# A change to a kernel

A Trainium2 kernel in raw Bass for eight cores. Each change is traced through the code before it is run; then its result is given, and at the end why.

## The inputs

From the reference program:

~~~python
kernel_name = 'mk_xattn_seq_d4_seqx_r8_eb9bf3'
~~~

The reference program's inputs, by name, type and shape, before any split over the cores:

~~~text
x: float32 [8, 100, 256]
ctx_1024: float32 [8, 1444, 128]
pos_1xS: int32 [1, 100]
mask_BxS2_bk0: bool [8, 1444]
mask_BxS_ik0: int32 [8, 100]
L0_xattn_ln_q_g: float32 [256]
L0_xattn_ln_q_b: float32 [256]
L0_xattn_Wq: float32 [256, 1024]
L0_xattn_Wkv: float32 [128, 2048]
L0_xattn_Wo: float32 [1024, 256]
L0_xattn_attn_gate: float32 [1]
L0_xattn_ln_ff_g: float32 [256]
L0_xattn_ln_ff_b: float32 [256]
L0_xattn_W1: float32 [256, 1024]
L0_xattn_W2: float32 [1024, 256]
L0_xattn_ff_gate: float32 [1]
L1_xattn_ln_in_w: float32 [256]
L1_xattn_ln_post_attn_w: float32 [256]
L1_xattn_ln_post_cross_w: float32 [256]
L1_xattn_v_qkv: float32 [256, 768]
L1_xattn_l_qkv: float32 [256, 768]
L1_xattn_v_dense: float32 [256, 256]
L1_xattn_l_dense: float32 [256, 256]
L1_xattn_cq_w: float32 [256, 128]
L1_xattn_ckv_w: float32 [128, 256]
L1_xattn_cdense_w: float32 [128, 256]
L1_xattn_v_gate: float32 [256, 688]
L1_xattn_v_up: float32 [256, 688]
L1_xattn_v_down: float32 [688, 256]
L1_xattn_l_gate: float32 [256, 688]
L1_xattn_l_up: float32 [256, 688]
L1_xattn_l_down: float32 [688, 256]
L2_xattn_W_mem: float32 [256, 128]
L2_xattn_W_gate: float32 [256, 512]
L2_xattn_b_gate: float32 [256]
L2_xattn_norm_w: float32 [256]
L3_xattn_W_mem: float32 [256, 128]
L3_xattn_W_gate: float32 [256, 512]
L3_xattn_b_gate: float32 [256]
L3_xattn_norm_w: float32 [256]
~~~

## The kernel

This version passes the check below. Parts that the changes do not touch are left out, as marked.

~~~python
import numpy as np
import concourse.bass as bass
from concourse import mybir
from contextlib import ExitStack
FP32 = mybir.dt.float32
FP32R = mybir.dt.float32r
U8 = mybir.dt.uint8
I32 = mybir.dt.int32
ALU = mybir.AluOpType
ACT = mybir.ActivationFunctionType
AX = mybir.AxisListType
CORES = 8
P = 128
S, D = 100, 256
C = D // P
SK, DM = 1444, 128
HEADS = 16
DH0 = 64
F0 = HEADS * DH0
M0 = F0 // P
HD1, CHD1 = 16, 8
FF1 = 688
FC1 = -(-FF1 // P)
BIG = 3.0e38
CAUSAL = 1.0e30
FMAX = 3.4e38
CHUNKS, FULL = 12, 10
TAIL = (SK - FULL * P) // 2
assert FULL * P + 2 * TAIL == SK
PIECES = [(0, 512), (512, 1024), (1024, SK)]
NP = len(PIECES)
def chunk_rows(c):
    return P if c < FULL else TAIL
def chunk_start(c):
    return c * P if c < FULL else FULL * P + (c - FULL) * TAIL
BLOCKS = [(P, 0, 4), (P, 4, 8), (P, 8, FULL), (TAIL, FULL, CHUNKS)]
UNITS0 = [[P] * 4, [P] * 3, [P] * 3, [P, P, HEADS * S - 12 * P]]
QUADS = 4
ROUNDS = HEADS // QUADS
HQ = P // QUADS
EARLY = (3, 2, 9)
RING = 3
FILL0 = (-1, -1, -1, 0, 1, 3, 5, 6, 7)
TILES1 = ROUNDS * CHUNKS
CVW = 2 * HQ - 2 * CHD1
# ... lines 46 to 49 left out
REST_SLOT = 2 * QUADS - 1
MAX_ROW = 3 * CHD1
# ... lines 52 to 56 left out
QP = 4
GU = [[0, 1, 2], [3, 4], [5]]
VEC = {n: k for k, n in enumerate(
    ["ln_q_g", "ln_q_b", "ln_ff_g", "ln_ff_b", "ln_in", "ln_cross", "ln_post", "n2", "n3", "b2", "b3"])}
SIGNS = 2 * len(VEC)
NVEC = SIGNS + 3 + ROUNDS
VAR_BANK = [1, 1, 1, 1, 7, 4, 4]
TOKEN_COL = {2: 0, 5: 1}
def build_layers(nc, ins, out):
    ctx = ExitStack()
    with ctx:
        def sb(name, shape, dt=FP32):
            return ctx.enter_context(nc.sbuf_tensor(name, shape, dt))
        def sem(name):
            return ctx.enter_context(nc.semaphore(name))
        x = sb("x", [P, C, S])
        xc = sb("xc", [P, C, S])
        xn = sb("xn", [P, C, S])
        xe = sb("xe", [P, 2, C, S])
        rstd = sb("rstd", [P, S])
        mean0 = sb("mean0", [P, S])
        wo_mean = sb("wo_mean", [P, M0])
        rtok = sb("rtok", [P, 2])
        lm = sb("lm", [P, S])
        vm = sb("vm", [P, S])
        cossin = sb("cossin", [P, 2, S])
        vec = sb("vec", [P, NVEC])
        ident = sb("ident", [P, P])
        avg = sb("avg", [P, P])
# ... lines 86 to 88 left out
        eps5 = sb("eps5", [P, 1])
        eps6 = sb("eps6", [P, 1])
        warm = sb("warm", [P, 16])
        tgate = sb("tgate", [P, 2])
        negmin3 = sb("negmin3", [P, 8, NP])
        negmax = sb("negmax", [P, 8])
        den = sb("den", [P, 8])
        den3 = sb("den3", [P, NP])
        rdn = sb("rdn", [P, 8])
        rec16 = sb("rec16", [P, 2, HEADS])
        diag = sb("diag", [P, 4, P])
        rbc = sb("rbc", [P, 512])
        big8 = sb("big8", [P, M0, S])
        rawT = sb("rawT", [P, SK])
# ... lines 103 to 105 left out
        bias = sb("bias", [P, SK])
        qr = sb("qr", [P, 2, HEADS * S], FP32R)
        pt = sb("pt", [P, RING, 2, 512], FP32R)
        ptm = sb("ptm", [P, RING * QUADS * S])
# ... lines 110 to 118 left out
        wmemT = sb("wmemT", [P, 2, D])
        wgate = sb("wgate", [P, 2, 4, D])
        ps = ctx.enter_context(nc.psum_tensor("ps", [P, 8, 512], FP32))
# ... lines 122 to 174 left out
        probs = wide[0:S, 1, :]
        qm = flat[:, 0:S]
        oT = flat[:, 100:200]
        gate = flat[:, 400:600].rearrange("p (c t) -> p c t", c=C)
        fused = flat[:, 600:800].rearrange("p (c t) -> p c t", c=C)
        def vcol(name, c):
            return vec[:, 2 * VEC[name] + c:2 * VEC[name] + c + 1]
        token_of = vec[0:S, SIGNS:SIGNS + 1]
        q_lo_rows, q_sign = (vec[:, SIGNS + n:SIGNS + n + 1] for n in range(1, 3))
        def round_rows(r):
            return vec[:, SIGNS + 3 + r:SIGNS + 4 + r]
# ... lines 186 to 189 left out
        mean_mm, centred, squared, var_mm = sem("mean_mm"), sem("centred"), sem("squared"), sem("var_mm")
        std_ok, norm_step, norm_ok = sem("std_ok"), sem("norm_step"), sem("norm_ok")
        tok_std, tok_ok, gfold = sem("tok_std"), sem("tok_ok"), sem("gfold")
        gates_ok, q0_odd, pos_ok, cossin_mm, cossin_ok, vm_ok = (
            sem(n) for n in ("gates_ok", "q0_odd", "pos_ok", "cossin_mm", "cossin_ok", "vm_ok"))
        DENSE = ["q0", "o0", "f1", "f2", "qk", "rt", "vt", "d1", "cq", "cd", "gu", "dn",
                 "qm2", "qm3", "mc2", "mc3", "g2", "g3"]
        mm = {n: sem(f"{n}_mm") for n in DENSE}
        ev = {n: sem(f"{n}_ev") for n in DENSE if n not in ("o0", "rt", "cq", "gu", "mc2", "mc3")}
        xe_l = sem("xe_l")
        ATT = ["q_mm", "q_hi", "q_lo", "t_hi", "t_lo", "n_hi", "n_lo", "bias", "s_mm", "s_neg", "nmax", "p_exp", "rden",
# ... lines 201 to 205 left out
        rope, kbd_ok, kbd_p, sa_s, sa_x, sa_den, sa_e, sa_t, sa_pt, sa_pv, sa_rec, sa_rb = (
            sem(n) for n in ("rope", "kbd_ok", "kbd_p", "sa_s", "sa_x", "sa_den", "sa_e", "sa_t", "sa_pt", "sa_pv",
                             "sa_rec", "sa_rb"))
        wo_sums = sem("wo_sums")
        sa_made, fold_mm, fold_ok = sem("sa_made"), sem("fold_mm"), sem("fold_ok")
        gu_silu, gu_h, gu_v = sem("gu_silu"), sem("gu_h"), sem("gu_v")
        AM = {l: {n: sem(f"a{l}_{n}") for n in ["s_mm", "nmax", "p_exp", "rden", "t_mm", "pt_a", "pt_v",
                                                "pv_mm", "rb_mm", "rb_sb", "o_ev"]} for l in (2, 3)}
        fuse = sem("fuse")
        stored = sem("stored")
        def wait(eng, s, n):
            if n > 0:
                eng.wait_ge(s, n)
        def unit_index(g, u):
            return sum(len(x_) for x_ in UNITS0[:g]) + u
        def unit_col(g, u):
            return P * unit_index(g, u)
        def slot0(g, u):
            return 4 * (g % 2) + u
        def plan0(k):
            if k == 0:
                pieces = [(1, u, j) for u in range(len(UNITS0[1])) for j in range(NP)]
                return list(zip(FILL0, pieces))
            if k == len(UNITS0) - 1:
                return []
            pieces = [(k + 1, u, j) for u in range(len(UNITS0[k + 1])) for j in range(NP)]
            n = len(pieces)
            return [(m * 8 // n, it) for m, it in enumerate(pieces)]
        EXPS = [4, 8, 9, 10]
        EXP_LAG = 1
        C0_STEP = 6
        RDEN0, RB0, COSSIN = 1, 8, 4
        def piece1(n):
            return *ROWS1[n // NP], n % NP
        def slot1(n):
            r, u = ROWS1[n // NP]
            return REST_SLOT if r is None else QUADS * (r % 2) + u
        def bank1(t):
            return 3 + t % RING if t < WIDE1 else (3 + t - WIDE1) % (2 * RING)
        STEPS1 = TILES1 // STEP1
        def pieces_by(t):
            return min(PIECES1, AHEAD1 + t + 1 + min(1, max(t, 0) // 4))
        def pieces1(t):
            return range(pieces_by(t - 1), pieces_by(t))
        NEG_STEP = {}
# ... lines 251 to 255 left out
        def _(sp):
            def ld(dst, src, s):
                sp.dma_start(dst, src).then_inc(load[s], 16)
# ... lines 259 to 293 left out
            def stack(r, n, part):
                for g in range(QUADS):
                    row, of = HQ * g + n * CHD1, HQ * g + r * CHD1
                    ld(kst[row:row + CHD1, r, :].bitcast(FP32), part[of:of + CHD1, :].bitcast(FP32), f"kst{r}")
            sp.wait_ge(k_one, 1)
            sp.wait_ge(k_hi, NP)
            stack(0, 0, khi)
            stack(0, 2, khi)
            sp.wait_ge(k_fin, NP)
            stack(0, 1, klo)
            for r in range(1, ROUNDS):
# ... lines 305 to 312 left out
            for e in range(2):
                ld(wdown[:, e, 0:FC1 - 1, :],
                   ins["down"][e, 0:(FC1 - 1) * P, :].rearrange("(c p) n -> p c n", p=P), "down")
                ld(wdown[0:FF1 % P, e, FC1 - 1, :], ins["down"][e, (FC1 - 1) * P:FF1, :], "down")
            sp.wait_ge(norm_ok, 2 * 4)
            sp.dma_start(out, x[:, :, :]).then_inc(stored, 16)
            sp.wait_ge(stored, 16)
        @block.tensor
        def _(pe):
            def mean():
                pe.wait_ge(load["x"], 16)
                pe.wait_ge(consts, 1)
                for c in range(C):
                    last = pe.matmul(ps[:, 0, 0:S], avg[:, :], x[:, c, :], start=c == 0, stop=c == C - 1)
                last.then_inc(mean_mm, 1)
            def var(n):
                pe.wait_ge(squared, n + 1)
                for c in range(C):
                    last = pe.matmul(ps[:, VAR_BANK[n], 0:S], avg[:, :], xn[:, c, :], start=c == 0, stop=c == C - 1)
                if n in TOKEN_COL:
                    for c in range(C):
                        last = pe.matmul(ps[0:S, VAR_BANK[n], P:P + 1], xn[:, c, :], avg[:, 0:1],
                                         start=c == 0, stop=c == C - 1)
                last.then_inc(var_mm, 1)
            def dense(dst, ops):
                for n, (w, v) in enumerate(ops):
                    last = pe.matmul(dst, w, v, start=n == 0, stop=n == len(ops) - 1)
                return last
            def k_piece(j):
                k0, k1 = PIECES[j]
                if j == 0:
                    pe.wait_ge(load["l1att"], 64)
                    pe.wait_ge(A0["s_neg"], NP * 13)
                pe.matmul(ps[:, j, 0:k1 - k0], wck[:, :], rawT[:, k0:k1], start=True, stop=True).then_inc(k_mm, 1)
            def cv_tile(t):
                if t == 2:
                    pe.wait_ge(fold_ok, 1)
                for c in range(4 * t, 4 * t + 4):
                    last = pe.matmul(ps[0:chunk_rows(c), 6 + t % 2, (c % 4) * DM:(c % 4 + 1) * DM],
                                     rawT[:, chunk_start(c):chunk_start(c) + chunk_rows(c)], wcv[:, :],
                                     start=True, stop=True)
                last.then_inc(cv_mm, 1)
            def keep_warm(n, bank):
                for _ in range(n):
                    pe.matmul(ps[:, bank, :], qlo[:, 0:P], qlo[:, 0:512], start=True, stop=True)
            def start_clock(n):
                for _ in range(n):
                    pe.matmul(ps[:, 7, 0:P], avg[:, :], ones[:, :], start=True, stop=True)
# ... lines 361 to 365 left out
            start_clock(EARLY[2])
            pe.wait_ge(norm_ok, 2)
            pe.wait_ge(load["wq"], 16)
            for m in range(M0):
# ... lines 370 to 374 left out
            for xq in range(QP):
                if xq % 2 == 0:
                    pe.wait_ge(ev["q0"], xq // 2 + 1)
                    pe.wait_ge(q0_odd, xq // 2 + 1)
                for i in range(2):
# ... lines 380 to 397 left out
            def t0_tile(k, c):
                tt = k * CHUNKS + c
                if c == 0:
                    pe.wait_ge(a["p_exp"], unit_index(k, len(UNITS0[k]) - 1) + 1)
                wait(pe, a["pt_lo"], tt - RING + 1)
                for u in range(len(UNITS0[k])):
                    last = pe.transpose(ps[0:chunk_rows(c), 3 + tt % RING, u * P:(u + 1) * P],
                                        wide[:, slot0(k, u), chunk_start(c):chunk_start(c) + chunk_rows(c)],
                                        ident[:, :])
                last.then_inc(a["t_mm"], 1)
            def pv0_tile(k, c):
                tt, kr, w = k * CHUNKS + c, chunk_rows(c), sum(UNITS0[k])
                for n, block_ in enumerate(BLOCKS):
                    if k == 0 and c == block_[1]:
                        pe.wait_ge(a["n_lo"], n + 1)
                if c == 0:
                    wait(pe, a["o_ev"], k)
                pe.wait_ge(a["pt_lo"], tt + 1)
                for i, (lh, rh) in enumerate([(nhi, pthi), (nhi, ptlo), (nlo, pthi)]):
                    last = pe.matmul(ps[:, 6, 0:w], lh[0:kr, c, :], rh[0:kr, tt % RING, 0:w],
                                     start=c == 0 and i == 0, stop=c == CHUNKS - 1 and i == 2)
                last.then_inc(a["pv_mm"], 1)
            def rb0(k):
                s = slot0(k, 0)
                pe.wait_ge(a["rden"], k + 1)
                wait(pe, a["rb_sb"], k)
                if k == 0:
                    pe.wait_ge(cossin_ok, 1)
                for u, rows in enumerate(UNITS0[k]):
                    last = pe.transpose(ps[:, 7, u * P:u * P + rows],
                                        rdn[0:rows, s + u:s + u + 1].to_broadcast([rows, P]), ident[0:rows, 0:rows])
                last.then_inc(a["rb_mm"], 1)
            def c0_heads(ns):
                for h in ns:
                    r, p_ = DH0 * (h % 2), h // 2
                    last = pe.matmul(ps[r:r + DH0, p_ // 4, (p_ % 4) * S:(p_ % 4 + 1) * S],
                                     wv0[:, h * DH0:(h + 1) * DH0], outT[:, h * S:(h + 1) * S], start=True, stop=True)
                return last
# ... lines 436 to 466 left out
            def o0_rows(first, end):
                for m in range(C):
                    for p_ in range(first, end):
                        last = pe.matmul(ps[:, 4 + m, 0:S], wo[:, p_, m * P:(m + 1) * P], big8[:, p_, :],
                                         start=p_ == 0, stop=p_ == M0 - 1)
                return last
# ... lines 473 to 503 left out
            def experts(w, c0, c1):
                return [(w[:, e, c, c0:c1], xe[:, e, c, :]) for e in range(2) for c in range(C)]
# ... lines 506 to 593 left out
            def neg1_rows(first, count):
                for i in range(count):
                    last = pe.transpose(ps[0:HQ, 7, i * P:(i + 1) * P], negs[:, first + i, :], ident[:, :])
                last.then_inc(b["neg_t"], 1)
            def neg1(r):
                pe.wait_ge(b["nmax"], 1 if r == 0 else r + 2)
                if r == 0:
                    pe.wait_ge(fold_ok, 2)
                neg1_rows(0 if r == 0 else FULL1 + 2 + (r - 1) * FULL1, FULL1 + 1 if r == 0 else FULL1)
            def neg1_rest():
                pe.wait_ge(b["nmax"], 2)
                neg1_rows(FULL1 + 1, 1)
# ... lines 606 to 631 left out
            def den1(r):
                pe.wait_ge(b["pv_cp"], r + 1)
                pe.matmul(ps[:, 7, 0:S], densel[:, r, :], csum[:, r, :], start=r == 0, stop=r == ROUNDS - 1)\
                  .then_inc(b["den_mm"], 1)
# ... lines 636 to 672 left out
            def gu_batch(i):
                for g in range(2):
                    for m in GU[i]:
                        rows = min(P, FF1 - m * P)
                        k = (m - GU[i][0]) * S
                        last = dense(ps[0:rows, 2 * i + g, k:k + S],
                                     [(wgu[:, g, e, c, m * P:m * P + rows], xe[:, e, c, :])
                                      for e in range(2) for c in range(C)])
                    last.then_inc(mm["gu"], 1)
            def down_batch(i):
                pe.wait_ge(gu_v, i + 1)
                for c in GU[i]:
                    rows = min(P, FF1 - c * P)
                    for m in range(C):
                        for e in range(2):
                            last = pe.matmul(ps[:, 6 + m, 0:S], wdown[0:rows, e, c, m * P:(m + 1) * P],
                                             hexp[0:rows, e, c, :], start=c == 0 and e == 0,
                                             stop=c == FC1 - 1 and e == 1)
                return last
# ... lines 692 to 697 left out
            for l in (2, 3):
                a_ = AM[l]
                if l == 2:
                    pe.wait_ge(fold_ok, 2)
                    pe.wait_ge(ev["dn"], 1)
                else:
                    keep_warm(4, 6)
                    pe.wait_ge(gfold, 2 * C + 1)
                    pe.wait_ge(fuse, 2)
                src = x if l == 2 else fused
                dense(ps[:, 3, 0:S], [(wmem[:, l - 2, c, :], src[:, c, :]) for c in range(C)]).then_inc(mm[f"qm{l}"], 1)
                def gate_x(m):
                    for n in range(C):
                        pe.matmul(ps[:, 5 + 2 * m, 0:S], wgate[:, l - 2, n, m * P:(m + 1) * P], x[:, n, :],
                                  start=n == 0, stop=False)
                if l == 2:
                    gate_x(0)
                else:
                    var(5)
                pe.wait_ge(ev[f"qm{l}"], 1)
                for j, (k0, k1) in enumerate(PIECES):
                    pe.matmul(ps[0:S, j, 0:k1 - k0], qm, rawT[:, k0:k1], start=True, stop=True).then_inc(a_["s_mm"], 1)
                if l == 3:
                    pe.wait_ge(norm_ok, 2 * 3)
                    gate_x(0)
                gate_x(1)
                def transposes(j):
                    pe.wait_ge(a_["p_exp"], j + 1)
                    for c in range(4 * j, 4 * j + 4):
                        kr, ks = chunk_rows(c), chunk_start(c)
                        bank = 3 + j if j < 2 else 2 if c < FULL else 1
                        last = pe.transpose(ps[0:kr, bank, (c % 4) * S:(c % 4 + 1) * S], probs[:, ks:ks + kr],
                                            ident[0:S, 0:S])
                    last.then_inc(a_["t_mm"], 1)
                def pv(c0, c1):
                    for c in range(c0, c1):
                        kr = chunk_rows(c)
                        last = pe.matmul(ps[:, 6, 0:S], rawn[0:kr, c, :], ptm[0:kr, c * S:(c + 1) * S],
                                         start=c == 0, stop=c == CHUNKS - 1)
                    return last
                keep_warm(4, 6)
                transposes(0)
                keep_warm(1, 6)
                transposes(1)
                pe.wait_ge(a_["pt_v"], 1)
                pv(0, 4)
                transposes(2)
                pe.wait_ge(a_["pt_v"], 2)
                pv(4, 8)
                pe.wait_ge(a_["rden"], 1)
                pe.transpose(ps[:, 0, 0:S], rdn[0:S, 0:1].to_broadcast([S, P]), ident[0:S, 0:S]).then_inc(a_["rb_mm"], 1)
                pe.wait_ge(a_["pt_a"], 1)
                pe.wait_ge(a_["pt_v"], 3)
                pv(8, CHUNKS).then_inc(a_["pv_mm"], 1)
                keep_warm(2, 3)
                pe.wait_ge(a_["o_ev"], 1)
                for m in range(C):
                    pe.matmul(ps[:, 5 + 2 * m, 0:S], wgate[:, l - 2, 2, m * P:(m + 1) * P], oT, start=False, stop=True)\
                      .then_inc(mm[f"g{l}"], 1)
                for c in range(C):
                    last = pe.matmul(ps[:, 1, c * S:(c + 1) * S], wmemT[:, l - 2, c * P:(c + 1) * P], oT,
                                     start=True, stop=True)
                last.then_inc(mm[f"mc{l}"], 1)
            var(6)
        @block.scalar
        def _(act):
            tables = [0]
            def table(func):
                act.activation(warm[:, tables[0]:tables[0] + 1], eps5[:, 0:1], func)
                tables[0] += 1
            def norm(n, then, centre=False, token=None):
                if centre:
                    act.wait_ge(centred, n + 1)
                    src = xc
                else:
                    if n == 2:
                        act.wait_ge(ev["f2"], 1)
                    elif n == 3:
                        act.wait_ge(ev["d1"], 1)
                    elif n == 4:
                        act.wait_ge(ev["cd"], 1)
                    src = x
                if n < 5:
                    act.activation(xn[:, :, :], src[:, :, :], ACT.Square).then_inc(squared, 1)
                act.wait_ge(var_mm, n + 1)
                act.activation(rstd[:, :], ps[:, VAR_BANK[n], 0:S], ACT.Sqrt, bias=(eps5 if centre else eps6)[:, 0:1])\
                   .then_inc(std_ok, 1)
                if token is not None:
                    act.activation(rtok[0:S, token:token + 1], ps[0:S, VAR_BANK[n], P:P + 1], ACT.Sqrt,
                                   bias=eps6[0:S, 0:1]).then_inc(tok_std, 1)
                if then is not None:
                    table(then)
            def k_hi_piece(j):
                k0, k1 = PIECES[j]
                act.wait_ge(k_mm, j + 1)
                act.activation(khi[:, k0:k1], ps[:, j, 0:k1 - k0], ACT.Copy).then_inc(k_hi, 1)
            def cv_out(t):
                act.wait_ge(cv_mm, t + 1)
                if t == 0:
                    act.wait_ge(A1["made"], 1)
                n = HQ // 2
                for k, (rows, c0, c1) in enumerate([(P, 0, 4)] if t < 2 else [(P, 0, 2), (TAIL, 2, 4)]):
                    bank = ps[0:rows, 6 + t % 2, :].rearrange("p (c g s d) -> p c g s d", c=4, g=QUADS, s=2)
                    for side in range(2):
                        last = act.activation(cvx[0:rows, 4 * t + c0:4 * t + c1, :, side * HQ:side * HQ + n],
                                              bank[:, c0:c1, :, side, :], ACT.Copy)
                    last.then_inc(cv_ok, 1)
# ... lines 805 to 809 left out
            for half in range(2):
                act.wait_ge(mm["q0"], half + 1)
                act.activation(qbd[0:DH0, 4 * half:4 * half + 4, 0, :],
                               ps[0:DH0, 2 + half, 0:4 * S].rearrange("p (m t) -> p m t", m=4), ACT.Copy, scale=DH0 ** -0.5)\
                   .then_inc(ev["q0"], 1)
            def t0_hi(j):
                k0, k1 = PIECES[j]
                act.activation(thi[:, k0:k1], rawT[:, k0:k1], ACT.Copy).then_inc(a["t_hi"], 1)
            def q0_hi(xq):
                act.wait_ge(a["q_mm"], xq + 1)
                act.activation(qhi[:, 4 * S * xq:4 * S * (xq + 1)], ps[:, 4 + xq, 0:4 * S], ACT.Copy).then_inc(a["q_hi"], 1)
            act.wait_ge(load["ctxT"], 16)
            t0_hi(0)
# ... lines 823 to 827 left out
            def p0_exp(g, u):
                s, m = slot0(g, u), UNITS0[g][u]
                act.wait_ge(a["nmax"], unit_index(g, u) + 1)
                act.activation(wide[0:m, s, :], wide[0:m, s, :], ACT.Exp, bias=negmax[0:m, s:s + 1], scale=-1.0,
                               accum_out=den[0:m, s:s + 1]).then_inc(a["p_exp"], 1)
            def pt0_hi(k, c):
                tt, kr, w = k * CHUNKS + c, chunk_rows(c), sum(UNITS0[k])
                wait(act, a["pv_mm"], tt - RING + 1)
                act.wait_ge(a["t_mm"], tt + 1)
                act.activation(pthi[0:kr, tt % RING, 0:w], ps[0:kr, 3 + tt % RING, 0:w], ACT.Copy).then_inc(a["pt_hi"], 1)
            def rb0_out(k):
                w = sum(UNITS0[k])
                wait(act, a["o_ev"], k)
                act.wait_ge(a["rb_mm"], k + 1)
                act.activation(rbc[:, 0:w], ps[:, 7, 0:w], ACT.Copy).then_inc(a["rb_sb"], 1)
            def c0_out(n, first, end):
                act.wait_ge(a["c_mm"], n)
                act.activation(big8[:, first:end, :], ps[:, first // 4, first % 4 * S:(first % 4 + end - first) * S]
                               .rearrange("p (m t) -> p m t", t=S), ACT.Copy).then_inc(a["c_ev"], 1)
# ... lines 847 to 904 left out
            for n in range(4):
# ... lines 906 to 909 left out
                for h in range(4):
                    act.activation(sself[:, n, h * S:(h + 1) * S], ps[0:S, n, h * S:(h + 1) * S], ACT.Exp,
                                   bias=rec16[0:S, 0, 4 * n + h:4 * n + h + 1]).then_inc(sa_e, 1)
            for n in range(4):
                act.wait_ge(sa_t, n + 1)
                act.activation(ptself[:, n, :], ps[0:S, n, 0:4 * S], ACT.Copy).then_inc(sa_pt, 1)
            table(ACT.Sqrt)
            norm(3, ACT.Exp)
            cv_out(2)
            b = A1
            def p1_exp(t):
                kr = chunk_rows(t % CHUNKS)
                wait(act, b["pv_mm"], t - RING1 + 1)
                act.wait_ge(b["st_mm"], t + 1)
                act.activation(pt32[0:kr, t % RING1, 0:QUADS * S], ps[0:kr, bank1(t), 0:QUADS * S], ACT.Exp)\
                   .then_inc(b["p_exp"], 1)
            def pv1_out(r):
                act.wait_ge(b["pv_mm"], CHUNKS * (r + 1))
                act.activation(csum[:, r, :], ps[:, 6, 0:S], ACT.Copy).then_inc(b["pv_cp"], 1)
            for p_ in range(STEPS1 + 1):
                if p_ < STEPS1:
# ... lines 931 to 942 left out
            for l in (2, 3):
                a_ = AM[l]
                if l == 3:
                    table(ACT.Sqrt)
                act.wait_ge(mm[f"qm{l}"], 1)
                act.activation(qm, ps[:, 3, 0:S], ACT.Copy, scale=D ** -0.5).then_inc(ev[f"qm{l}"], 1)
                if l == 3:
                    norm(5, ACT.Exp, token=1)
                act.wait_ge(a_["nmax"], 1)
                for j, (k0, k1) in enumerate(PIECES):
                    act.activation(probs[:, k0:k1], ps[0:S, j, 0:k1 - k0], ACT.Exp, bias=negmax[0:S, 0:1],
                                   scale=1.0 if l == 2 else rtok[0:S, 1:2],
                                   accum_out=den3[0:S, j:j + 1]).then_inc(a_["p_exp"], 1)
                act.wait_ge(a_["t_mm"], 3)
                act.activation(ptm[:, 8 * S:10 * S], ps[:, 2, 0:2 * S], ACT.Copy).then_inc(a_["pt_a"], 1)
                act.wait_ge(a_["rb_mm"], 1)
                act.activation(rbc[:, 0:S], ps[:, 0, 0:S], ACT.Copy).then_inc(a_["rb_sb"], 1)
                table(ACT.Sigmoid)
                for m in range(C):
                    act.wait_ge(mm[f"g{l}"], m + 1)
                    act.activation(gate[:, m, :], ps[:, 5 + 2 * m, 0:S], ACT.Sigmoid, bias=vcol(f"b{l}", m))\
                       .then_inc(ev[f"g{l}"], 1)
            table(ACT.Sqrt)
            norm(6, None)
        @block.vector
        def _(dve):
            steps = [0]
            def chain(ins_):
                steps[0] += 1
                ins_.then_inc(norm_step, 1)
                dve.wait_ge(norm_step, steps[0])
            def both(ap):
                return ap.unsqueeze(1).to_broadcast([P, C, S])
            def centre(n):
                dve.wait_ge(mean_mm, n + 1)
                dve.tensor_tensor(xc[:, :, :], x[:, :, :], both(ps[:, 0, 0:S]), ALU.subtract).then_inc(centred, 1)
            def norm(n, g, bvec=None, src=x, dst=xn):
                dve.wait_ge(std_ok, n + 1)
                chain(dve.reciprocal(rstd[:, :], rstd[:, :]))
                if bvec is not None:
                    for c in range(C):
                        last = dve.scalar_tensor_tensor(xn[:, c, :], src[:, c, :], vcol(g, c), rstd[:, :],
                                                        ALU.mult, ALU.mult)
                    chain(last)
                    for c in range(C):
                        dve.tensor_scalar(xn[:, c, :], xn[:, c, :], vcol(bvec, c), None, ALU.add).then_inc(norm_ok, 1)
                    return
                for c in range(C):
                    dve.scalar_tensor_tensor(dst[:, c, :], src[:, c, :], vcol(g, c), rstd[:, :], ALU.mult, ALU.mult)\
                       .then_inc(norm_ok, 1)
            def operands(name, g):
                dve.wait_ge(ev[name], 1)
                dve.wait_ge(vm_ok, 3)
                for e, m in enumerate((vm, lm)):
                    for c in range(C):
                        last = dve.scalar_tensor_tensor(xe[:, e, c, :], x[:, c, :], vcol(g, c), m[:, :], ALU.mult, ALU.mult)
                last.then_inc(xe_l, 1)
            def deviations(n):
                dve.wait_ge(std_ok, n + 1)
                chain(dve.reciprocal(rstd[:, :], rstd[:, :]))
            def token_deviations(k):
                dve.wait_ge(tok_std, k + 1)
                dve.reciprocal(rtok[0:S, k:k + 1], rtok[0:S, k:k + 1]).then_inc(tok_ok, 1)
            def residual(name, bank, gcol=None):
                dve.wait_ge(mm[name], 1)
                if gcol is None:
                    dve.tensor_tensor(x[:, :, :], ps[:, bank:bank + 2, 0:S], x[:, :, :], ALU.add).then_inc(ev[name], 1)
                else:
                    dve.scalar_tensor_tensor(x[:, :, :], ps[:, bank:bank + 2, 0:S], tgate[:, gcol:gcol + 1], x[:, :, :],
                                             ALU.mult, ALU.add).then_inc(ev[name], 1)
            def k_lo_piece(j):
                k0, k1 = PIECES[j]
                dve.wait_ge(k_hi, j + 1)
                dve.tensor_tensor(klo[:, k0:k1], ps[:, j, 0:k1 - k0], khi[:, k0:k1].bitcast(FP32), ALU.subtract)\
                   .then_inc(k_fin, 1)
# ... lines 1018 to 1028 left out
            def t0_lo(j):
                k0, k1 = PIECES[j]
                dve.wait_ge(a["t_hi"], j + 1)
                dve.tensor_tensor(tlo[:, k0:k1], rawT[:, k0:k1], thi[:, k0:k1].bitcast(FP32), ALU.subtract)\
                   .then_inc(a["t_lo"], 1)
            def q0_lo(xq):
                c0, c1 = 4 * S * xq, 4 * S * (xq + 1)
                dve.wait_ge(a["q_hi"], xq + 1)
                dve.tensor_tensor(qlo[:, c0:c1], ps[:, 4 + xq, 0:4 * S], qhi[:, c0:c1].bitcast(FP32), ALU.subtract)\
                   .then_inc(a["q_lo"], 1)
# ... lines 1039 to 1057 left out
                    dve.tensor_reduce(negmax[0:m, s:s + 1], negmin3[0:m, s, :], AX.X, ALU.min).then_inc(a["nmax"], 1)
            def r0den(g):
                s, e = slot0(g, 0), slot0(g, 0) + len(UNITS0[g])
                dve.wait_ge(a["p_exp"], unit_index(g, len(UNITS0[g]) - 1) + 1)
                wait(dve, a["rb_mm"], g)
                last_rows = UNITS0[g][-1]
                if last_rows < P:
                    dve.reciprocal(rdn[:, s:e - 1], den[:, s:e - 1])
                    dve.reciprocal(rdn[0:last_rows, e - 1:e], den[0:last_rows, e - 1:e]).then_inc(a["rden"], 1)
                else:
                    dve.reciprocal(rdn[:, s:e], den[:, s:e]).then_inc(a["rden"], 1)
            def pt0_lo(k, c):
                tt, kr, w = k * CHUNKS + c, chunk_rows(c), sum(UNITS0[k])
                dve.wait_ge(a["pt_hi"], tt + 1)
                dve.tensor_tensor(ptlo[0:kr, tt % RING, 0:w], ps[0:kr, 3 + tt % RING, 0:w],
                                  pthi[0:kr, tt % RING, 0:w].bitcast(FP32), ALU.subtract).then_inc(a["pt_lo"], 1)
            def o0_ev(k):
                w, c0 = sum(UNITS0[k]), unit_col(k, 0)
                dve.wait_ge(a["pv_mm"], (k + 1) * CHUNKS)
                dve.wait_ge(a["rb_sb"], k + 1)
                dve.tensor_tensor(outT[:, c0:c0 + w], ps[:, 6, 0:w], rbc[:, 0:w], ALU.mult).then_inc(a["o_ev"], 1)
# ... lines 1079 to 1186 left out
            def neg1_out(r):
                dve.wait_ge(b["neg_t"], 1 if r == 0 else r + 2)
                w = QUADS * S if r == 0 else FULL1 * P
                dve.tensor_tensor(qf[0:HQ, r, 0:w], ps[0:HQ, 7, 0:w], qf[0:HQ, r, 0:w].bitcast(FP32), ALU.add)\
                   .then_inc(b["q_z"], 1)
            def neg1_rest_out():
                dve.wait_ge(b["neg_t"], 2)
                rest = ps[0:HQ, 7, 0:HQ * (ROUNDS - 1)].rearrange("p (r c) -> p r c", c=HQ)[:, :, 0:REST1]
                dve.tensor_tensor(qf[0:HQ, 1:ROUNDS, FULL1 * P:QUADS * S], rest,
                                  qf[0:HQ, 1:ROUNDS, FULL1 * P:QUADS * S].bitcast(FP32), ALU.add).then_inc(b["q_z"], 1)
            def u1(r):
                dve.wait_ge(b["pv_cp"], r + 1)
                if r == 0:
                    dve.tensor_scalar(cT, csum[:, r, :], round_rows(r), None, ALU.mult).then_inc(b["u_ok"], 1)
                else:
                    dve.wait_ge(b["u_ok"], r)
                    dve.scalar_tensor_tensor(cT, csum[:, r, :], round_rows(r), cT, ALU.mult, ALU.add).then_inc(b["u_ok"], 1)
# ... lines 1204 to 1229 left out
            for i, ms in enumerate(GU):
                rows, m0, m1 = min(P, FF1 - ms[0] * P), ms[0], ms[-1] + 1
                def tokens(ap):
                    return ap[0:rows].unsqueeze(1).to_broadcast([rows, len(ms), S])
                def bank(g):
                    return ps[0:rows, 2 * i + g, 0:len(ms) * S].rearrange("p (m t) -> p m t", t=S)
                dve.wait_ge(mm["gu"], 2 * i + 1)
                dve.tensor_tensor(gsilu[0:rows, m0:m1, :], bank(0), tokens(rstd[:, :]), ALU.mult).then_inc(gu_h, 1)
                dve.wait_ge(mm["gu"], 2 * i + 2)
                for e, re in enumerate((rv, rl)):
# ... lines 1240 to 1243 left out
                    last = dve.tensor_tensor(hexp[0:rows, e, m0:m1, :], hexp[0:rows, e, m0:m1, :],
                                             gsilu[0:rows, m0:m1, :], ALU.mult)
                last.then_inc(gu_v, 1)
            residual("dn", 6)
            for l in (2, 3):
                a_ = AM[l]
                for j, (k0, k1) in enumerate(PIECES):
                    dve.wait_ge(a_["s_mm"], j + 1)
                    last = dve.tensor_reduce(negmin3[0:S, 0, j:j + 1], ps[0:S, j, 0:k1 - k0], AX.X, ALU.max)
                chain(last)
                if l == 2:
                    dve.tensor_reduce(negmax[0:S, 0:1], negmin3[0:S, 0, :], AX.X, ALU.max, negate=True).then_inc(a_["nmax"], 1)
                else:
                    chain(dve.tensor_reduce(negmax[0:S, 1:2], negmin3[0:S, 0, :], AX.X, ALU.max, negate=True))
                    dve.wait_ge(tok_ok, 2)
                    dve.tensor_tensor(negmax[0:S, 0:1], negmax[0:S, 1:2], rtok[0:S, 1:2], ALU.mult).then_inc(a_["nmax"], 1)
                for j in range(2):
                    dve.wait_ge(a_["t_mm"], j + 1)
                    dve.tensor_copy(ptm[:, 4 * j * S:4 * (j + 1) * S], ps[:, 3 + j, 0:4 * S]).then_inc(a_["pt_v"], 1)
                dve.wait_ge(a_["p_exp"], NP)
                chain(dve.tensor_reduce(den[0:S, 0:1], den3[0:S, :], AX.X, ALU.add))
                dve.reciprocal(rdn[0:S, 0:1], den[0:S, 0:1]).then_inc(a_["rden"], 1)
                dve.wait_ge(a_["t_mm"], 3)
                dve.tensor_copy(ptm[0:TAIL, 10 * S:12 * S], ps[0:TAIL, 1, 2 * S:4 * S]).then_inc(a_["pt_v"], 1)
                dve.wait_ge(a_["rb_sb"], 1)
                dve.wait_ge(a_["pv_mm"], 1)
                dve.tensor_tensor(oT, ps[:, 6, 0:S], rbc[:, 0:S], ALU.mult).then_inc(a_["o_ev"], 1)
                dve.wait_ge(ev[f"g{l}"], 2)
                dve.wait_ge(mm[f"mc{l}"], 1)
                mc = ps[:, 1, 0:2 * S].rearrange("p (c t) -> p c t", c=C)
                dve.tensor_tensor(gate[:, :, :], mc, gate[:, :, :], ALU.mult).then_inc(fuse, 1)
                dve.wait_ge(fuse, 2 * (l - 2) + 1)
                dve.tensor_tensor(fused[:, :, :], x[:, :, :], gate[:, :, :], ALU.add).then_inc(fuse, 1)
                dve.wait_ge(fuse, 2 * (l - 2) + 2)
                dve.tensor_tensor(xn[:, :, :], fused[:, :, :], fused[:, :, :], ALU.mult).then_inc(squared, 1)
                norm(l + 3, f"n{l}", src=fused, dst=x)
                if l == 2:
                    token_deviations(1)
        @block.gpsimd
        def _(pool):
            pool.memset(avg[:, :], 1.0 / D)
            pool.memset(eps5[:, :], 1e-5)
            pool.memset(eps6[:, :], 1e-6).then_inc(consts, 1)
            pool.memset(ones[:, :], 1.0)
            pool.memset(vm[:, :], 0.0).then_inc(consts, 1)
# ... lines 1289 to 1292 left out
            pool.wait_ge(load["mask"], 32)
            pool.tensor_scalar(bias[:, :], mask_u8, BIG, -BIG, ALU.mult, ALU.add).then_inc(a["bias"], 1)
            pool.wait_ge(load["ctx"], 32)
            for n, (rows, c0, c1) in enumerate(BLOCKS):
                pool.tensor_copy(nhi[0:rows, c0:c1, :], rawn[0:rows, c0:c1, :]).then_inc(a["n_hi"], 1)
                pool.wait_ge(a["n_hi"], n + 1)
                pool.tensor_tensor(nlo[0:rows, c0:c1, :], rawn[0:rows, c0:c1, :], nhi[0:rows, c0:c1, :].bitcast(FP32),
# ... lines 1300 to 1304 left out
            pool.wait_ge(pos_ok, 2)
            pool.tensor_tensor(pos_f, pos_f, pos_neg, ALU.add).then_inc(pos_ok, 1)
            pool.wait_ge(pos_ok, 3)
            pool.tensor_scalar(pos_f, pos_f, 0.0, float(S - 1), ALU.max, ALU.min).then_inc(pos_ok, 1)
            pool.wait_ge(pos_ok, 4)
            pool.wait_ge(load["consts"], 16)
            pool.tensor_scalar(onehot, pos_f[0:S, :], token_of, None, ALU.is_equal).then_inc(pos_ok, 1)
            pool.tensor_scalar(tt_one, tt_i, 1.0, None, ALU.is_equal).then_inc(vm_ok, 1)
            pool.wait_ge(vm_ok, 1)
            pool.tensor_tensor(vm[:, 0:S - 1], tt_one[:, 0:S - 1], tt_one[:, 1:S], ALU.mult).then_inc(vm_ok, 1)
            pool.wait_ge(vm_ok, 2)
            pool.tensor_scalar(lm[:, :], vm[:, :], -1.0, 1.0, ALU.mult, ALU.add).then_inc(vm_ok, 1)
            pool.wait_ge(load["l1att"], 64)
            for c in range(C):
# ... lines 1319 to 1358 left out
                pool.tensor_scalar(wmem[:, 1, c, :], wmem[:, 1, c, :], vcol("n2", c), None, ALU.mult).then_inc(gfold, 1)
    return nc
def _columns(v):
    return v.reshape(C, P).T
def _chunks(w):
    return w.reshape(-1, P, w.shape[1]).transpose(1, 0, 2)
def _stacked(w):
    s = np.zeros((w.shape[0], ROUNDS, QUADS, HQ), w.dtype)
    heads = w.reshape(w.shape[0], QUADS, ROUNDS, CHD1).transpose(0, 2, 1, 3)
    for n in range(3):
        s[:, :, :, n * CHD1:(n + 1) * CHD1] = heads
    return s.reshape(w.shape[0], ROUNDS, P)
# ... lines 1371 to 1383 left out
        ident=np.eye(P, dtype=f), rot=rot, postab=np.concatenate([np.cos(ang), np.sin(ang) * sign], 1).astype(f),
# ... lines 1385 to 1387 left out
def kernel(**inputs):
# ... lines 1389 to 1413 left out
        wmemT=np.stack([g[f"L{n}_xattn_W_mem"].T for n in (2, 3)]),
# ... lines 1415 to 1418 left out
    for core in range(CORES):
# ... lines 1420 to 1423 left out
    aps = {n[3:]: nc.dram_tensor(n, v.shape, mybir.dt.from_np(v.dtype), kind="ExternalInput").ap()
           for n, v in maps[0].items()}
    out = nc.dram_tensor("out_xT", (P, C, S), FP32, kind="ExternalOutput").ap()
# ... lines 1427 to 1430 left out
~~~

## The check

Each version is built for the chip and then run in the instruction-level simulator with its race detector on. The run must end, and the outputs must be finite and agree with the reference within bounds. A version can fail by a data race, a semaphore race, a deadlock, NaN or inf, wrong values, a read of memory that it has not written, or a refusal by the build. The simulator fills memory that was never written with NaN and refuses most reads of bytes that still belong to an earlier tile. The race detector takes semaphore waits and drains, with what follows from them, as order. Queue order serves between TensorE's matmuls and transposes, except in the row-tile case below; on another engine it does not order a compute instruction's write after an earlier compute instruction's read, whatever the distance. It also counts as data races, when nothing orders them, two engines on one PSUM bank and 32-partition quadrant, reads included; two matmuls from different row tiles of one tiling mode into one bank and quadrant; and two Pool instructions in which different Q7 cores both read or both write the same 16 partitions, the cores being counted from each operand's start partition. A wait on an engine's compute instruction covers its earlier compute instructions. Most reads of SBUF or PSUM bytes last written under another tensor's name are refused, padding included.

## Change 1, to the kernel above

~~~diff
--- before.py
+++ after.py
@@ -61,7 +61,8 @@
 SIGNS = 2 * len(VEC)
 NVEC = SIGNS + 3 + ROUNDS
 VAR_BANK = [1, 1, 1, 1, 7, 4, 4]
-TOKEN_COL = {2: 0, 5: 1}
+TOKEN_COL = {2: 0, 5: 1, 6: 2}
+PARTS = [(0, 2, 0), (2, 4, 0), (4, 8, 1), (8, 12, 2)]
 def build_layers(nc, ins, out):
     ctx = ExitStack()
     with ctx:
@@ -76,7 +77,7 @@
         rstd = sb("rstd", [P, S])
         mean0 = sb("mean0", [P, S])
         wo_mean = sb("wo_mean", [P, M0])
-        rtok = sb("rtok", [P, 2])
+        rtok = sb("rtok", [P, 3])
         lm = sb("lm", [P, S])
         vm = sb("vm", [P, S])
         cossin = sb("cossin", [P, 2, S])
@@ -93,7 +94,7 @@
         negmin3 = sb("negmin3", [P, 8, NP])
         negmax = sb("negmax", [P, 8])
         den = sb("den", [P, 8])
-        den3 = sb("den3", [P, NP])
+        den3 = sb("den3", [P, len(PARTS)])
         rdn = sb("rdn", [P, 8])
         rec16 = sb("rec16", [P, 2, HEADS])
         diag = sb("diag", [P, 4, P])
@@ -209,9 +210,9 @@
         wo_sums = sem("wo_sums")
         sa_made, fold_mm, fold_ok = sem("sa_made"), sem("fold_mm"), sem("fold_ok")
         gu_silu, gu_h, gu_v = sem("gu_silu"), sem("gu_h"), sem("gu_v")
-        AM = {l: {n: sem(f"a{l}_{n}") for n in ["s_mm", "nmax", "p_exp", "rden", "t_mm", "pt_a", "pt_v",
+        AM = {l: {n: sem(f"a{l}_{n}") for n in ["s_mm", "nmax", "p_exp", "rden", "t_mm", "pt_v",
                                                 "pv_mm", "rb_mm", "rb_sb", "o_ev"]} for l in (2, 3)}
-        fuse = sem("fuse")
+        fuse, spread_mm = sem("fuse"), sem("spread_mm")
         stored = sem("stored")
         def wait(eng, s, n):
             if n > 0:
@@ -330,10 +331,21 @@
                 for c in range(C):
                     last = pe.matmul(ps[:, VAR_BANK[n], 0:S], avg[:, :], xn[:, c, :], start=c == 0, stop=c == C - 1)
                 if n in TOKEN_COL:
-                    for c in range(C):
-                        last = pe.matmul(ps[0:S, VAR_BANK[n], P:P + 1], xn[:, c, :], avg[:, 0:1],
-                                         start=c == 0, stop=c == C - 1)
+                    last = token_sums(n)
                 last.then_inc(var_mm, 1)
+            def token_sums(n):
+                for c in range(C):
+                    last = pe.matmul(ps[0:S, VAR_BANK[n], P:P + 1], xn[:, c, :], avg[:, 0:1],
+                                     start=c == 0, stop=c == C - 1)
+                return last
+            def token_var(n):
+                pe.wait_ge(squared, n + 1)
+                token_sums(n).then_inc(var_mm, 1)
+            def token_spread(n):
+                k = TOKEN_COL[n]
+                pe.wait_ge(tok_ok, k + 1)
+                pe.transpose(ps[:, VAR_BANK[n], 0:S], rtok[0:S, k:k + 1].to_broadcast([S, P]), ident[0:S, 0:S])\
+                  .then_inc(spread_mm, 1)
             def dense(dst, ops):
                 for n, (w, v) in enumerate(ops):
                     last = pe.matmul(dst, w, v, start=n == 0, stop=n == len(ops) - 1)
@@ -703,7 +715,7 @@
                 else:
                     keep_warm(4, 6)
                     pe.wait_ge(gfold, 2 * C + 1)
-                    pe.wait_ge(fuse, 2)
+                    pe.wait_ge(fuse, 2 * C)
                 src = x if l == 2 else fused
                 dense(ps[:, 3, 0:S], [(wmem[:, l - 2, c, :], src[:, c, :]) for c in range(C)]).then_inc(mm[f"qm{l}"], 1)
                 def gate_x(m):
@@ -713,52 +725,56 @@
                 if l == 2:
                     gate_x(0)
                 else:
-                    var(5)
+                    token_var(5)
                 pe.wait_ge(ev[f"qm{l}"], 1)
                 for j, (k0, k1) in enumerate(PIECES):
                     pe.matmul(ps[0:S, j, 0:k1 - k0], qm, rawT[:, k0:k1], start=True, stop=True).then_inc(a_["s_mm"], 1)
+                    if l == 3 and j == 0:
+                        token_spread(5)
                 if l == 3:
                     pe.wait_ge(norm_ok, 2 * 3)
                     gate_x(0)
                 gate_x(1)
-                def transposes(j):
-                    pe.wait_ge(a_["p_exp"], j + 1)
-                    for c in range(4 * j, 4 * j + 4):
-                        kr, ks = chunk_rows(c), chunk_start(c)
-                        bank = 3 + j if j < 2 else 2 if c < FULL else 1
-                        last = pe.transpose(ps[0:kr, bank, (c % 4) * S:(c % 4 + 1) * S], probs[:, ks:ks + kr],
-                                            ident[0:S, 0:S])
+                def transposes(n):
+                    c0, c1, _ = PARTS[n]
+                    pe.wait_ge(a_["p_exp"], n + 1)
+                    wait(pe, a_["pt_v"], n - 1)
+                    for c in range(c0, c1):
+                        kr, ks, k = chunk_rows(c), chunk_start(c), (c - c0) * S
+                        bank = 3 + n % 2
+                        if c >= FULL:
+                            bank, k = 2, (c - FULL) * S
+                        last = pe.transpose(ps[0:kr, bank, k:k + S], probs[:, ks:ks + kr], ident[0:S, 0:S])
                     last.then_inc(a_["t_mm"], 1)
-                def pv(c0, c1):
+                def pv(n):
+                    c0, c1, _ = PARTS[n]
+                    pe.wait_ge(a_["pt_v"], n + 1 if n < 3 else 5)
                     for c in range(c0, c1):
                         kr = chunk_rows(c)
                         last = pe.matmul(ps[:, 6, 0:S], rawn[0:kr, c, :], ptm[0:kr, c * S:(c + 1) * S],
                                          start=c == 0, stop=c == CHUNKS - 1)
                     return last
-                keep_warm(4, 6)
+                keep_warm(2, 6)
                 transposes(0)
-                keep_warm(1, 6)
                 transposes(1)
-                pe.wait_ge(a_["pt_v"], 1)
-                pv(0, 4)
+                pv(0)
                 transposes(2)
-                pe.wait_ge(a_["pt_v"], 2)
-                pv(4, 8)
+                pv(1)
+                transposes(3)
+                pv(2)
                 pe.wait_ge(a_["rden"], 1)
                 pe.transpose(ps[:, 0, 0:S], rdn[0:S, 0:1].to_broadcast([S, P]), ident[0:S, 0:S]).then_inc(a_["rb_mm"], 1)
-                pe.wait_ge(a_["pt_a"], 1)
-                pe.wait_ge(a_["pt_v"], 3)
-                pv(8, CHUNKS).then_inc(a_["pv_mm"], 1)
+                pv(3).then_inc(a_["pv_mm"], 1)
                 keep_warm(2, 3)
                 pe.wait_ge(a_["o_ev"], 1)
                 for m in range(C):
                     pe.matmul(ps[:, 5 + 2 * m, 0:S], wgate[:, l - 2, 2, m * P:(m + 1) * P], oT, start=False, stop=True)\
                       .then_inc(mm[f"g{l}"], 1)
                 for c in range(C):
-                    last = pe.matmul(ps[:, 1, c * S:(c + 1) * S], wmemT[:, l - 2, c * P:(c + 1) * P], oT,
-                                     start=True, stop=True)
-                last.then_inc(mm[f"mc{l}"], 1)
-            var(6)
+                    pe.matmul(ps[:, 1 + c, 0:S], wmemT[:, l - 2, c * P:(c + 1) * P], oT,
+                              start=True, stop=True).then_inc(mm[f"mc{l}"], 1)
+            token_var(6)
+            token_spread(6)
         @block.scalar
         def _(act):
             tables = [0]
@@ -780,8 +796,9 @@
                 if n < 5:
                     act.activation(xn[:, :, :], src[:, :, :], ACT.Square).then_inc(squared, 1)
                 act.wait_ge(var_mm, n + 1)
-                act.activation(rstd[:, :], ps[:, VAR_BANK[n], 0:S], ACT.Sqrt, bias=(eps5 if centre else eps6)[:, 0:1])\
-                   .then_inc(std_ok, 1)
+                if n < 5:
+                    act.activation(rstd[:, :], ps[:, VAR_BANK[n], 0:S], ACT.Sqrt, bias=(eps5 if centre else eps6)[:, 0:1])\
+                       .then_inc(std_ok, 1)
                 if token is not None:
                     act.activation(rtok[0:S, token:token + 1], ps[0:S, VAR_BANK[n], P:P + 1], ACT.Sqrt,
                                    bias=eps6[0:S, 0:1]).then_inc(tok_std, 1)
@@ -949,21 +966,20 @@
                 if l == 3:
                     norm(5, ACT.Exp, token=1)
                 act.wait_ge(a_["nmax"], 1)
-                for j, (k0, k1) in enumerate(PIECES):
-                    act.activation(probs[:, k0:k1], ps[0:S, j, 0:k1 - k0], ACT.Exp, bias=negmax[0:S, 0:1],
+                for n, (c0, c1, j) in enumerate(PARTS):
+                    k0, k1, at = chunk_start(c0), min(SK, chunk_start(c1 - 1) + P), PIECES[j][0]
+                    act.activation(probs[:, k0:k1], ps[0:S, j, k0 - at:k1 - at], ACT.Exp, bias=negmax[0:S, 0:1],
                                    scale=1.0 if l == 2 else rtok[0:S, 1:2],
-                                   accum_out=den3[0:S, j:j + 1]).then_inc(a_["p_exp"], 1)
-                act.wait_ge(a_["t_mm"], 3)
-                act.activation(ptm[:, 8 * S:10 * S], ps[:, 2, 0:2 * S], ACT.Copy).then_inc(a_["pt_a"], 1)
+                                   accum_out=den3[0:S, n:n + 1]).then_inc(a_["p_exp"], 1)
+                table(ACT.Sigmoid)
                 act.wait_ge(a_["rb_mm"], 1)
                 act.activation(rbc[:, 0:S], ps[:, 0, 0:S], ACT.Copy).then_inc(a_["rb_sb"], 1)
-                table(ACT.Sigmoid)
                 for m in range(C):
                     act.wait_ge(mm[f"g{l}"], m + 1)
                     act.activation(gate[:, m, :], ps[:, 5 + 2 * m, 0:S], ACT.Sigmoid, bias=vcol(f"b{l}", m))\
                        .then_inc(ev[f"g{l}"], 1)
             table(ACT.Sqrt)
-            norm(6, None)
+            norm(6, None, token=2)
         @block.vector
         def _(dve):
             steps = [0]
@@ -1003,6 +1019,12 @@
             def token_deviations(k):
                 dve.wait_ge(tok_std, k + 1)
                 dve.reciprocal(rtok[0:S, k:k + 1], rtok[0:S, k:k + 1]).then_inc(tok_ok, 1)
+            def token_norm(n, g):
+                k = TOKEN_COL[n]
+                dve.wait_ge(spread_mm, k)
+                for c in range(C):
+                    dve.scalar_tensor_tensor(x[:, c, :], fused[:, c, :], vcol(g, c), ps[:, VAR_BANK[n], 0:S], ALU.mult,
+                                             ALU.mult).then_inc(norm_ok, 1)
             def residual(name, bank, gcol=None):
                 dve.wait_ge(mm[name], 1)
                 if gcol is None:
@@ -1247,9 +1269,13 @@
             residual("dn", 6)
             for l in (2, 3):
                 a_ = AM[l]
+                if l == 3:
+                    token_deviations(1)
                 for j, (k0, k1) in enumerate(PIECES):
                     dve.wait_ge(a_["s_mm"], j + 1)
                     last = dve.tensor_reduce(negmin3[0:S, 0, j:j + 1], ps[0:S, j, 0:k1 - k0], AX.X, ALU.max)
+                    if l == 3 and j == 0:
+                        token_norm(5, "n2")
                 chain(last)
                 if l == 2:
                     dve.tensor_reduce(negmax[0:S, 0:1], negmin3[0:S, 0, :], AX.X, ALU.max, negate=True).then_inc(a_["nmax"], 1)
@@ -1257,28 +1283,33 @@
                     chain(dve.tensor_reduce(negmax[0:S, 1:2], negmin3[0:S, 0, :], AX.X, ALU.max, negate=True))
                     dve.wait_ge(tok_ok, 2)
                     dve.tensor_tensor(negmax[0:S, 0:1], negmax[0:S, 1:2], rtok[0:S, 1:2], ALU.mult).then_inc(a_["nmax"], 1)
-                for j in range(2):
-                    dve.wait_ge(a_["t_mm"], j + 1)
-                    dve.tensor_copy(ptm[:, 4 * j * S:4 * (j + 1) * S], ps[:, 3 + j, 0:4 * S]).then_inc(a_["pt_v"], 1)
-                dve.wait_ge(a_["p_exp"], NP)
+                for n in range(3):
+                    c0, c1, _ = PARTS[n]
+                    dve.wait_ge(a_["t_mm"], n + 1)
+                    dve.tensor_copy(ptm[:, c0 * S:c1 * S], ps[:, 3 + n % 2, 0:(c1 - c0) * S]).then_inc(a_["pt_v"], 1)
+                dve.wait_ge(a_["p_exp"], len(PARTS))
                 chain(dve.tensor_reduce(den[0:S, 0:1], den3[0:S, :], AX.X, ALU.add))
                 dve.reciprocal(rdn[0:S, 0:1], den[0:S, 0:1]).then_inc(a_["rden"], 1)
-                dve.wait_ge(a_["t_mm"], 3)
-                dve.tensor_copy(ptm[0:TAIL, 10 * S:12 * S], ps[0:TAIL, 1, 2 * S:4 * S]).then_inc(a_["pt_v"], 1)
+                dve.wait_ge(a_["t_mm"], 4)
+                dve.tensor_copy(ptm[:, 8 * S:FULL * S], ps[:, 4, 0:(FULL - 8) * S]).then_inc(a_["pt_v"], 1)
+                dve.tensor_copy(ptm[0:TAIL, FULL * S:CHUNKS * S], ps[0:TAIL, 2, 0:(CHUNKS - FULL) * S]).then_inc(a_["pt_v"], 1)
                 dve.wait_ge(a_["rb_sb"], 1)
                 dve.wait_ge(a_["pv_mm"], 1)
                 dve.tensor_tensor(oT, ps[:, 6, 0:S], rbc[:, 0:S], ALU.mult).then_inc(a_["o_ev"], 1)
-                dve.wait_ge(ev[f"g{l}"], 2)
-                dve.wait_ge(mm[f"mc{l}"], 1)
-                mc = ps[:, 1, 0:2 * S].rearrange("p (c t) -> p c t", c=C)
-                dve.tensor_tensor(gate[:, :, :], mc, gate[:, :, :], ALU.mult).then_inc(fuse, 1)
-                dve.wait_ge(fuse, 2 * (l - 2) + 1)
-                dve.tensor_tensor(fused[:, :, :], x[:, :, :], gate[:, :, :], ALU.add).then_inc(fuse, 1)
-                dve.wait_ge(fuse, 2 * (l - 2) + 2)
-                dve.tensor_tensor(xn[:, :, :], fused[:, :, :], fused[:, :, :], ALU.mult).then_inc(squared, 1)
-                norm(l + 3, f"n{l}", src=fused, dst=x)
-                if l == 2:
-                    token_deviations(1)
+                step = 2 * C * (l - 2)
+                for c in range(C):
+                    dve.wait_ge(ev[f"g{l}"], c + 1)
+                    dve.wait_ge(mm[f"mc{l}"], c + 1)
+                    dve.tensor_tensor(gate[:, c, :], ps[:, 1 + c, 0:S], gate[:, c, :], ALU.mult).then_inc(fuse, 1)
+                for c in range(C):
+                    dve.wait_ge(fuse, step + c + 1)
+                    dve.tensor_tensor(fused[:, c, :], x[:, c, :], gate[:, c, :], ALU.add).then_inc(fuse, 1)
+                for c in range(C):
+                    dve.wait_ge(fuse, step + C + c + 1)
+                    last = dve.tensor_tensor(xn[:, c, :], fused[:, c, :], fused[:, c, :], ALU.mult)
+                last.then_inc(squared, 1)
+            token_deviations(2)
+            token_norm(6, "n3")
         @block.gpsimd
         def _(pool):
             pool.memset(avg[:, :], 1.0 / D)
~~~

### Trace

1. The hunks, in order.
 - `TOKEN_COL` gains `6: 2`. `PARTS` is new, with four parts mapped to score pieces 0, 0, 1, 2.
 - `rtok` grows to 3 columns and `den3` to 4.
 - `pt_a` is dropped from `AM`, and semaphore `spread_mm` is added.
 - PE: `token_sums`, `token_var` and `token_spread` work in bank 4. The fuse wait becomes `2 * C`. Transposes and `pv` go by part over banks 3, 4, 2 and 6. `mc` outputs go to banks 1 and 2, with two increments.
 - ACT: no `rstd` for n of 5 or more, four exps, no `ptm` copy, Sigmoid table earlier, `token=2` in the last norm.
 - DVE: `token_norm` is new, `token_deviations(1)` moves to the start of l=3, three copies plus two, and the fuse steps are done per column block.

2. Shapes of the parts. TAIL is (1444-1280)/2 = 82.
 - Part 0: k0=0, k1=128+128=256, bank 0 columns 0:256. Part 1: 256:512 of bank 0.
 - Part 2: 512:1024, bank 1 columns 0:512.
 - Part 3: k0=1024, chunk_start(11)=1362, 1362+128=1490, cut to 1444; bank 2 columns 0:420.
 - Together they cover every key once. Each exp writes one `den3` column, so `den3[0:S, :]` reads four written columns after `p_exp` reaches 4. The two grown tensors add 4 bytes each per partition.

3. Transposes and bank reuse.
 - n=0: chunks 0, 1 to bank 3. n=1: chunks 2, 3 to bank 4. n=2: chunks 4 to 7 to bank 3, columns 0:400, after `pt_v` 1. n=3: chunks 8, 9 to bank 4, columns 0:200, after `pt_v` 2, and chunks 10, 11 to bank 2, columns 0:200, 82 rows.
 - Does n=2 hit bank 3 while DVE reads part 0? `wait(pe, a_["pt_v"], n - 1)` asks for 1, the increment of that very copy. For n=3 it asks for 2, the bank 4 copy.
 - Bank 2 at n=3: the ACT exp on it is `p_exp` 4, which is waited; the DVE maximum precedes `nmax`, which precedes that exp. Closed.

4. Copies and `pv`. DVE copies `ptm` 0:200, 200:400, 400:800, then 800:1000 and, in 82 rows, 1000:1200. That makes `pt_v` 1, 2, 3, 4, 5. `pv(0..2)` wait for 1, 2, 3 and `pv(3)` for 5. Chunk c reads `c * S`, which matches. Bank 6 gets `start` at c=0 only, and the other matmuls in between use other banks, so the Trainium skill's bank-wide clearing by `first_mm` (PSUM page) does not reach it.

5. Can the order close a cycle? PE runs t0, t1, pv0, t2, pv1, t3, pv2, then waits for `rden`. DVE does three copies (needing t_mm 1, 2, 3), then `p_exp` 4, `rden`, then t_mm 4. t3 needs `pt_v` 2 and `p_exp` 4, and the exps need only `nmax`. t3 comes before the `rden` wait, and pv2 needs `pt_v` 3, which precedes `rden` on DVE. No cycle. The transpose into bank 0 follows `p_exp` 4, so the exp readers are done.

6. `keep_warm(2, 3)` writes bank 3 after `pv(3)`; the last reader of bank 3 is copy n=2, `pt_v` 3, waited. `keep_warm(2, 6)` precedes `pv(0)`; in l=3 the older reader of bank 6 is the l=2 `oT` product, waited through `o_ev`. For l=2 it is the `dn` residual, waited through `ev["dn"]`.

7. `mc` halves. PE writes bank 1 and then bank 2. DVE reads bank 1 after `mc` 1, possibly while PE writes bank 2: different banks. Are older readers of bank 2 gone? The DVE tail copy is `pt_v` 5, waited by `pv(3)`. The l=3 scores overwrite banks 1 and 2 after `fuse` 4, past both products. The gate halves wait for `ev` c+1, and ACT increments once per m.

8. The `fuse` counts. l=2: products 1, 2; sums 3, 4. The waits are 1, 2 before the sums and 3, 4 before the squares. l=3 has step 4: waits 5, 6, then 7, 8. PE's `2 * C` is 4, all of `fused` for l=2. The only incrementer is DVE, whose queue the Trainium skill gives as strict FIFO, so no other increment can meet a threshold. `squared` comes from the last square: ACT gives 5, then 6 and 7; `token_var` waits for 6 and 7.

9. The l=3 start, where a cycle might hide. PE: `qm`, `token_var(5)` (`var_mm` 6), wait for `ev["qm3"]`, score 0, then `tok_ok` 2. ACT: `qm` copy, `var_mm` 6, `rtok` column 1, `tok_std` 2. DVE: waits for `tok_std` 2 first and gives `tok_ok` 2; then `s_mm` 1, reduce, `spread_mm` 1, two products. PE goes on from the spread to scores 1 and 2, then `norm_ok` 6. Every wait has an earlier supplier.

10. Bank 4 in that stretch. The sums write column 128, ACT reads it before `tok_std`, and the spread comes after `tok_ok`. DVE reads columns 0:100 in `token_norm`. Does `transposes(1)` overwrite under that read? It needs `p_exp`, after `nmax`, which DVE issues after `token_norm`, and PE also waits for `norm_ok` 6. Closed.

11. `token_norm` operands: `fused` in SBUF, a pointer scalar in SBUF, one PSUM tensor input, output in SBUF. This is one PSUM tensor input, as the PSUM page requires. The spread holds 1/deviation of token t in column t on all 128 partitions, so `x` = fused * gain * 1/rms, the same value as the removed norm.

12. DVE hazards against itself.
 - `token_norm(5)` writes `x`, which the l=2 sums read: `fuse` 3 and 4 were waited.
 - It reads `fused`, rewritten in l=3: `chain(last)` waits on the third reduce, which is later than the products and covers them. The same wait covers the `x` write before the l=3 sum.
 - PE readers: `qm` of l=3 precedes `s_mm` 1; `gate_x` of l=2 is older still. `xn` is rewritten in l=3 long after `token_var(5)`.

13. The end. `token_var(6)` gives `var_mm` 7; ACT `norm(6, None, token=2)` skips `rstd`, writes column 2, `tok_std` 3. DVE gives `tok_ok` 3; the spread gives `spread_mm` 2, and `token_norm` waits for k=2. `norm_ok` gets 2 from each call as before, so 6 and 8 still hold. `std_ok` has no waiter for n of 5 or more, since the DVE `norm(l + 3, ...)` calls are gone. Of the removed `pt_a`, both the increment and the wait went.

14. ACT tables: the Sigmoid load now precedes a Copy. The ScalarE page of the Trainium skill states that copy is in every set. The `warm` columns are as many as before. The `_constants` body is left out; the diff needs nothing new from it.

15. No fault is found. The riskiest access is bank 4 shared by token sums, spread and the transposes of parts 1 and 3; `tok_ok`, `norm_ok` 6 and `wait(pe, a_["pt_v"], n - 1)` close it. The forecast is a pass.

Verdict before the run: it passes the check (chance of passing: 91 in 100).

### Result

The version passed the check. It also gave the right result on a Trainium2 chip.

## Why change 1 passed

A near version failed with a data race:

~~~text
PsumBankConflict: PSUM bank conflict (core 0): DVE READ(ps) and the earlier PE WRITE(ps) both use PSUM bank 1, partitions 0-31, and nothing orders them: the earlier instruction is PE instruction #1117 and engine DVE is only synchronized with PE instructions through #1116.
Prior Instruction I-1676 :  PE Matmult out=[dt.float32@ps_set+612:[[4096, 128], [1, 100]]] in=[dt.float32@wide_set+100:[[10108, 128], [1, 100]], dt.float32@wmemT_set+128:[[512, 128], [1, 128]]] start_tensor_calc=True stop_tensor_calc=True tile_size=(128, 128) tile_position=(0, 0)  update:S[mc2_mm]++1
[cut]
~~~

From that version to this one:

~~~diff
--- before.py
+++ after.py
@@ -772,5 +772,5 @@
                       .then_inc(mm[f"g{l}"], 1)
                 for c in range(C):
-                    pe.matmul(ps[:, 1, c * S:(c + 1) * S], wmemT[:, l - 2, c * P:(c + 1) * P], oT,
+                    pe.matmul(ps[:, 1 + c, 0:S], wmemT[:, l - 2, c * P:(c + 1) * P], oT,
                               start=True, stop=True).then_inc(mm[f"mc{l}"], 1)
             token_var(6)
@@ -1301,5 +1301,5 @@
                     dve.wait_ge(ev[f"g{l}"], c + 1)
                     dve.wait_ge(mm[f"mc{l}"], c + 1)
-                    dve.tensor_tensor(gate[:, c, :], ps[:, 1, c * S:(c + 1) * S], gate[:, c, :], ALU.mult).then_inc(fuse, 1)
+                    dve.tensor_tensor(gate[:, c, :], ps[:, 1 + c, 0:S], gate[:, c, :], ALU.mult).then_inc(fuse, 1)
                 for c in range(C):
                     dve.wait_ge(fuse, step + c + 1)
~~~

The place that could most easily break is the pair of `wmemT` products. PE now increments `mm[f"mc{l}"]` after each one, and DVE starts on the first after `dve.wait_ge(mm[f"mc{l}"], c + 1)` with c=0. Nothing then orders the second matmul against that read.

In the near version both products went to `ps[:, 1, c * S:(c + 1) * S]`. The message shows it: DVE reads bank 1 while the earlier PE matmul, whose output is 100 columns of `ps` and whose weights are `wmemT_set+128` (c=1), is unordered. DVE is synchronised only through PE instruction #1116, and that matmul is #1117. Disjoint columns do not help. The rule, stated by the message and by the Trainium skill's PSUM page, goes by bank and 32-partition quadrant.

`ps[:, 1 + c, 0:S]` puts the second product in bank 2, so the early read of bank 1 meets no PE write. Bank 2 is free by then: its exp reader is covered by `p_exp` 4, and its DVE tail copy by `pt_v` 5, which `pv(3)` waits for. Before the change, a single increment after both matmuls protected the shared bank.

The trace in hindsight. The forecast was right. Step 7 decided it: "DVE reads bank 1 after `mc` 1, possibly while PE writes bank 2: different banks". That is exactly the pair the near version's message reports when both products share bank 1. One statement is false, without effect on the forecast: step 1 puts `token_sums` in bank 4, but `var(2)` also calls it, and `VAR_BANK[2]` is 1, as before the change; only the calls for n of 5 and 6 use bank 4. The result settles the doubts over the unseen lines, such as the `_constants` body that step 14 left aside, and over bank 4 in steps 10 and 15, which step 15 ranked as riskiest. The passing version also ran correctly on a Trainium2 chip. The near version on a chip is not run.

To carry over. When one semaphore increment after several matmuls is split into one per matmul so that the reader starts earlier, check that the outputs still to be written lie in other PSUM banks (or quadrants) than the one being read; disjoint columns are not enough.
